# A change to a kernel

A Trainium2 kernel in Tile. Each change is traced through the code before it is run; then its result is given, and at the end why.

## The inputs

From the reference program:

~~~python
kernel_name = 'mk_metaformer_d2_conv_nchw256_4e8ece'
~~~

The reference program's inputs, by name, type and shape:

~~~text
x: float32 [2, 256, 64, 64]
L0_conv_w_qk: float32 [512, 256]
L0_conv_qk_g: float32 [512]
L0_conv_qk_b: float32 [512]
L0_conv_qk_m: float32 [512]
L0_conv_qk_v: float32 [512]
L0_conv_w_v: float32 [256, 256]
L0_conv_v_g: float32 [256]
L0_conv_v_b: float32 [256]
L0_conv_v_m: float32 [256]
L0_conv_v_v: float32 [256]
L0_conv_w_pe: float32 [256, 1, 5, 5]
L0_conv_pe_g: float32 [256]
L0_conv_pe_b: float32 [256]
L0_conv_pe_m: float32 [256]
L0_conv_pe_v: float32 [256]
L0_conv_w_proj: float32 [256, 256]
L0_conv_pr_g: float32 [256]
L0_conv_pr_b: float32 [256]
L0_conv_pr_m: float32 [256]
L0_conv_pr_v: float32 [256]
L0_ffn_U_i: float32 [256, 256]
L0_ffn_V_i: float32 [256, 256]
L0_ffn_b_i: float32 [256]
L0_ffn_U_f: float32 [256, 256]
L0_ffn_V_f: float32 [256, 256]
L0_ffn_b_f: float32 [256]
L0_ffn_U_c: float32 [256, 256]
L0_ffn_V_c: float32 [256, 256]
L0_ffn_b_c: float32 [256]
L0_ffn_U_o: float32 [256, 256]
L0_ffn_V_o: float32 [256, 256]
L0_ffn_b_o: float32 [256]
L1_conv_w_hw: float32 [32, 1, 3, 3]
L1_conv_b_hw: float32 [32]
L1_conv_w_w: float32 [32, 1, 1, 11]
L1_conv_b_w: float32 [32]
L1_conv_w_h: float32 [32, 1, 11, 1]
L1_conv_b_h: float32 [32]
L1_conv_ln_g: float32 [32]
L1_conv_ln_b: float32 [32]
L1_conv_in_proj_w: float32 [128, 32]
L1_conv_conv1d_w: float32 [64, 1, 4]
L1_conv_conv1d_b: float32 [64]
L1_conv_x_proj_w: float32 [34, 64]
L1_conv_dt_proj_w: float32 [64, 2]
L1_conv_dt_proj_b: float32 [64]
L1_conv_A_log: float32 [64, 16]
L1_conv_D: float32 [64]
L1_conv_out_proj_w: float32 [32, 64]
L1_ffn_gate_w: float32 [256, 8]
L1_ffn_gate_b: float32 [8]
L1_ffn_W1: float32 [8, 256, 512]
L1_ffn_b1: float32 [8, 512]
L1_ffn_W2: float32 [8, 512, 256]
L1_ffn_b2: float32 [8, 256]
~~~

## The kernel

This version passes the check below. Parts that the changes do not touch are left out, as marked.

~~~python
from contextlib import ExitStack
import numpy as np
import concourse.bass as bass
import concourse.tile as tile
from concourse import mybir
from concourse.bass import ds
from concourse.masks import make_identity
F32 = mybir.dt.float32
BF16 = mybir.dt.bfloat16
I32 = mybir.dt.int32
AF = mybir.ActivationFunctionType
ALU = mybir.AluOpType
AX = mybir.AxisListType
PSUM = bass.MemoryType.PSUM
P = 128
B, C, HH, WW = 2, 256, 64, 64
N = HH * WW
HEADS, HD, AREA = 8, 32, 4
NA = N // AREA
AROWS = HH // AREA
CH = 64
STEPS = N // CH
WARM = 14
TOL = 2.0**-20
GC, DI, DS, DTR = 32, 64, 16, 2
ML = 1024
E, HID = 8, 512
TB, RB = 512, 256
_WIDTHS = [
    ("qk", 4 * 4), ("v", 4 * 2), ("pe", 4 * 2), ("pr", 4 * 2), ("w_pe", 2 * 25),
    ("ln_g", 1), ("ln_b", 1), ("c1_b", 1), ("dt_b", 1), ("D", 1), ("A_log", DS),
    ("lb", 6),
]
COL, NCOL = {}, 0
for _n, _w in _WIDTHS:
    COL[_n] = slice(NCOL, NCOL + _w)
    NCOL += _w
def window(d, size, lo=0, hi=None):
    hi = size if hi is None else hi
    return max(0, -(lo + d)), min(size, hi - lo - d)
class Shared:
    def __init__(self, tc, ctx, ap):
        nc = tc.nc
        cp = ctx.enter_context(tc.tile_pool(name="shared", bufs=1))
        self.x = cp.tile([P, 2, B, N], F32, name="x")
        self.tok = self.x.rearrange("p c b n -> p (c b n)").rearrange("p (w d) -> p w d", d=C)
        self.prm = cp.tile([P, NCOL], F32, name="prm")
        nc.scalar.dma_start(self.prm, ap["prm"])
        self.ident = cp.tile([P, P], F32, name="ident")
        make_identity(nc, self.ident)
        self.mean_w = cp.tile([P, P], F32, name="mean_w")
        nc.vector.memset(self.mean_w, 1.0 / C)
        self.eps5 = cp.tile([P, 1], F32, name="eps5")
        nc.vector.memset(self.eps5, 1e-5)
        self.eps6 = cp.tile([P, 1], F32, name="eps6")
        nc.vector.memset(self.eps6, 1e-6)
    def col(self, name, i=0, lo=0, hi=P):
        at = COL[name].start + i
        return self.prm[lo:hi, at : at + 1]
def bn_fold(nc, pool, eps, g, b, m, v, name):
    shape = list(g.shape)
    s = pool.tile(shape, F32, name=f"{name}_s")
    t = pool.tile(shape, F32, name=f"{name}_t")
    nc.scalar.activation(s, v, AF.Sqrt, bias=eps)
    nc.vector.reciprocal(s, s)
    nc.vector.tensor_tensor(s, s, g, ALU.mult)
    nc.vector.tensor_tensor(t, m, s, ALU.mult)
    nc.vector.tensor_tensor(t, b, t, ALU.subtract)
    return s, t
def area_attention(tc, sh, ap):
    nc, x = tc.nc, sh.x
    NM, NQ, GH = NA // P, NA // 512, HEADS // 2
    AREAS = [(b, a) for b in range(B) for a in range(AREA)]
    FULL, HALVES = slice(0, NA), [slice(512 * h, 512 * h + 512) for h in range(NQ)]
    with ExitStack() as ctx:
        cp = ctx.enter_context(tc.tile_pool(name="a_const", bufs=1))
        p1 = ctx.enter_context(tc.tile_pool(name="a_1", bufs=1))
# ... lines 78 to 82 left out
        for i, (b, a) in enumerate(AREAS):
            eng = nc.sync if i % 2 == 0 else nc.scalar
            cut = slice(a * NA, (a + 1) * NA)
# ... lines 86 to 97 left out
        held, xns, vhs, vts, qs, ks, kds, mxs, accs, ys, nms = ({} for _ in range(11))
        GROUPS = [(A, c) for A in range(len(AREAS)) for c in range(2)]
        HM = NM // NQ
# ... lines 101 to 117 left out
        def columns_of(half, part):
            return HALVES[half] if part is None else slice(512 * half + 256 * part, 512 * half + 256 * part + 256)
# ... lines 120 to 141 left out
        def mean_of_sum(A, half):
# ... lines 143 to 145 left out
        def variance_of_sum(A, half):
            average([temp("sq0", A)], temp("var", A), half, sh.eps6)
        def centre(A, c, at=FULL):
# ... lines 149 to 151 left out
        def square(A, c, at=FULL):
# ... lines 153 to 155 left out
        def root(A, part, at=FULL):
            n = (at.stop - at.start) // 32
            if part == 0:
                turned = temp("ln_t", A)[:, at]
                mark(nc.vector.transpose(turned, temp("var", A)[:, at]))
                held["turned", at.start] = turned.rearrange("p (k i) -> p k i", i=32)[:, :, 0]
                held["root", at.start] = p1.tile([P, NA // 32], F32, name="root")[:, :n]
            elif part == 3:
                y = held.pop(("root", at.start))
                mark(nc.vector.transpose(
                    temp("ln_r", A)[:, at].rearrange("p (k i) -> p k i", i=32),
                    y.unsqueeze(2).to_broadcast([P, n, 32]),
                ))
            else:
                cut = slice((part - 1) * n // 2, part * n // 2)
                y, t = held["root", at.start][:, cut], held["turned", at.start][:, cut]
                nc.gpsimd.tensor_tensor(y, t, minus_half.to_broadcast([P, n // 2]), ALU.pow)
        def scale(A, c, at=FULL):
# ... lines 174 to 188 left out
        def v_tokens(A, c, half):
# ... lines 190 to 213 left out
        def head(h):
            return slice(HD * h, HD * h + HD)
# ... lines 216 to 246 left out
        def join(G, half, eng=nc.gpsimd):
            nm = nms[G][:, :, :, HM * half : HM * half + HM]
            rest = p1.tile([P, GH, HM], F32, name="rest")
            parts = held["parts"] = p1.tile([P, GH, 3, HM], BF16, name="parts")
            least = nm[:, 0]
            if G == 0:
                nc.vector.tensor_tensor(rest, nm[:, 0], nm[:, 1], ALU.min)
                least = rest
            for i in range(2):
                eng.tensor_copy(parts[:, :, i], least)
                eng.tensor_tensor(rest if i == 0 else parts[:, :, 2], least, parts[:, :, i], ALU.subtract)
                least = rest
# ... lines 259 to 302 left out
        def shift(A, co):
            to = area(A)[:, co]
            nc.scalar.activation(to, to, AF.Identity, bias=t_pr[:, co : co + 1])
        def scores(G, n, m):
            tiles, k = [wide(), wide()], ks[G, m // HM]
            for h in range(GH):
                at = slice(HD * h, HD * h + 3)
# ... lines 310 to 338 left out
        def sums(G, n, exs):
# ... lines 340 to 342 left out
            y, turned, total = ys[GROUPS[G]][:, HALVES[n]], exs[0][:, 0], exs[0][:, 1]
            nc.vector.transpose(turned, ps)
            small = p1.tile([P, 512 // 32], F32, name="small")
            nc.vector.reciprocal(small, turned.rearrange("p (k i) -> p k i", i=32)[:, :, 0])
# ... lines 347 to 350 left out
        with ExitStack() as own:
# ... lines 352 to 361 left out
            def norm(at, half):
# ... lines 363 to 368 left out
                root(0, 0, at)
                root(0, 1, at)
                root(0, 2, at)
                yield
                root(0, 3, at)
# ... lines 374 to 382 left out
            for _ in first:
                pass
            query(0, 0, None, wide()[:, 0])
            key(0, 0, wide()[:, 0])
            next(second)
            maxima(0, 0)
            next(second)
            v_half(0, 0, 0)
            maxima(0, 1)
            v_half(0, 1, 0)
            maxima(0, 2)
            for _ in second:
                pass
            v_tokens(0, 0, 0)
            maxima(0, 3)
            key(0, 1, wide()[:, 0])
            nc.scalar.activation(p1.tile([P, 1], F32, name="idle"), sh.eps5, AF.Exp)
            v_half(0, 0, 1)
            maxima(0, 4)
            v_half(0, 1, 1)
            maxima(0, 5)
            query(1, 0)
            maxima(0, 6)
            key(1, 0)
            maxima(0, 7)
            join(0, 0, nc.vector)
            place(0, 0)
            query(0, 1)
            w_pe = cp.tile([P, 2, 25], F32, name="w_pe")
            for c in range(2):
                every = sh.prm[:, COL["w_pe"]].rearrange("p (c k) -> p c k", c=2)
                nc.vector.tensor_scalar(w_pe[:, c], every[:, c], s_pe[:, c : c + 1], None, ALU.mult)
            early[0] = None
        pe = ctx.enter_context(tc.tile_pool(name="a_ex", bufs=1))
        BEFORE = {2: [(0, place, 1)], 14: [(1, place, 0)]}
        BEFORE_AREA = [{4: [(1, square_sum)], 10: [(1, scale, 1)]}, {}]
        BEHIND = [
            {1: [(1, query, 1)], 11: [(2, key, 1)], 13: [(2, key, 0)], 15: [(2, query, 0)]},
            {
                0: [(1, query, 1, 0)], 4: [(1, query, 1, 1)], 8: [(2, query, 0, 0)], 9: [(2, key, 1)],
                12: [(2, query, 0, 1)], 13: [(2, key, 0)],
            },
        ]
        BEHIND_AREA = [
            {
                0: [(1, mean_of_sum, 1)], 1: [(-1, shift, 0)], 3: [(0, v_tokens, 0, 1)],
                4: [(1, variance_of_sum, 0)], 5: [(1, variance_of_sum, 1), (-1, shift, 1)], 6: [(0, v_tokens, 1, 0)],
                7: [(-1, output, 0, 0)], 8: [(-1, output, 1, 0, 0)], 9: [(-1, output, 0, 1)],
                12: [(-1, output, 1, 0, 1)], 14: [(0, v_tokens, 1, 1)],
            },
            {
                1: [(1, v_half, 0, 0)], 3: [(1, v_half, 1, 0), (2, mean_sum)], 5: [(-1, output, 1, 1)],
                6: [(2, mean_of_sum, 0)], 7: [(1, v_half, 0, 1)], 11: [(1, v_half, 1, 1)],
                15: [(1, v_tokens, 0, 0)],
            },
        ]
        LATE = {11: [(1, join, 0)], 15: [(2, key_difference), (1, join, 1)]}
        LATE_AREA = [
            {
                1: [(1, centre, 0), (1, centre, 1)], 2: [(1, square, 0)], 3: [(1, square, 1)],
                4: [(-1, add_taps, 1)], 5: [(1, root, 0)], 6: [(1, root, 1)], 7: [(1, root, 2)],
                9: [(1, root, 3), (1, scale, 0)],
            },
            {15: [(0, add_taps, 0)]},
        ]
        BEFORE_FIRST = {0: [(1, query, 1)], 5: [(0, place, 1)], 14: [(1, place, 0)]}
        BEHIND_FIRST = {**BEHIND[0], 0: [(1, key, 1)], 1: []}
        BEHIND_AREA_FIRST = {**BEHIND_AREA[0], 0: []}
        LATE_FIRST = {0: [(1, key_difference)], 3: [(0, join, 1)], **LATE}
        AHEAD = {t: [(1, t)] for t in range(16)}
        order = [(0, 8 + i) for i in range(8)] + [(1, i) for i in range(16)]
        AHEAD_FIRST = dict(AHEAD)
        for t in range(16):
            AHEAD_FIRST[t] = [order.pop(0) for _ in range(2 if t < 8 else 1)]
        TAPS = [
            [3, 0, 1, 1, 1, 0, 1, 2, 2, 0, 0, 2, 3, 1, 2, 0],
            [5, 1, 2, 1, 3, 0, 3, 2, 3, 1, 2, 2, 3, 1, 2, 0],
        ]
        TAPS_FIRST = [
            [0, 0, 0, 0, 1, 1, 1, 1, 1, 1, 2, 2, 3, 2, 3, 2],
            [2, 1, 2, 2, 2, 2, 2, 2, 2, 1, 2, 2, 2, 2, 2, 2],
        ]
        def works(G, t, *tables):
            A, c = GROUPS[G]
            mine, around = tables
            plan = [(f, G + k, a, len(GROUPS)) for k, f, *a in mine.get(t, ())]
            plan += [(f, A + k, a, len(AREAS)) for k, f, *a in around.get(t, ())]
            for f, at, a, end in plan:
                if 0 <= at < end:
                    f(at, *a)
        at_end = mybir.DependencyInfo(mybir.DependencyClass.Sync, mybir.DependencyReason.DATA)
        pending, due, total = None, {}, None
        conv = iter(())
        for g in range(16 * len(GROUPS)):
# ... lines 477 to 506 left out
            if t % 2 == 0:
                for _ in range(count):
# ... lines 509 to 512 left out
            if t % 2:
                for _ in range(count):
# ... lines 515 to 524 left out
        for half, at in enumerate(HALVES):
# ... lines 526 to 530 left out
            outs = [wide()[:, 0] for _ in range(2)]
# ... lines 532 to 539 left out
def root_steps(nc, pool, v, shape, eps, name="ir"):
    a, f, t = (pool.tile(shape, F32, name=f"{name}_{n}") for n in "aft")
# ... lines 542 to 550 left out
    for _ in range(3):
# ... lines 552 to 556 left out
def three_parts(nc, pool, rest, name):
    shape = list(rest.shape)
# ... lines 559 to 561 left out
    for i in range(3):
        nc.vector.tensor_copy(part, rest)
        nc.vector.tensor_copy(parts[32 * i : 32 * i + 1], part[32 * i : 32 * i + 1])
        if i < 2:
            nc.vector.tensor_tensor(rest, rest, part, ALU.subtract)
    return parts
def recurrence(tc, sh, ap, mx, chunks):
    nc, x, tok = tc.nc, sh.x, sh.tok
    xn, xrows = mx.xn, mx.xrows
    M, K = B * CH, 4
    AFTER, EARLY = STEPS - 16, 4
    with ExitStack() as ctx:
        cp = ctx.enter_context(tc.tile_pool(name="r_const", bufs=1))
# ... lines 575 to 581 left out
        def powers_of_two():
            for w, gates, factor in ((u, slice(0, 2), 0.5), (v, slice(0, 2), 0.25), (v, slice(2, 3), 0.5)):
# ... lines 584 to 597 left out
        def normalise(tag, steps, again):
            with ExitStack() as own:
                wp = own.enter_context(tc.tile_pool(name=f"r_norm{tag}", bufs=3))
                pt = own.enter_context(tc.tile_pool(name=f"r_psum_t{tag}", bufs=2, space=PSUM))
                pb = own.enter_context(tc.tile_pool(name=f"r_psum_b{tag}", bufs=2, space=PSUM))
                own.enter_context(tc.manual_schedule())
                def turn(j):
# ... lines 605 to 608 left out
                    turned = pt.tile([P, K, C], F32, name="turned")
                    for k in range(K):
                        turn_step(turned[:, k], j + k)
                    nc.scalar.copy(xr, turned)
# ... lines 613 to 638 left out
                for g, j in enumerate(steps):
# ... lines 640 to 643 left out
                    for _ in range(3):
# ... lines 645 to 653 left out
        def run(pool, ps, m, xin, h, hc, houts, beside=None, ahead=None):
# ... lines 655 to 665 left out
            for j, out in enumerate(houts):
# ... lines 667 to 674 left out
                turned = beside.turn(j - 1) if beside is not None and j else None
# ... lines 676 to 691 left out
                if turned is not None:
                    beside.add(j - 1, turned)
# ... lines 694 to 700 left out
        class Ahead:
            def __init__(self, xp, ps):
# ... lines 703 to 706 left out
                self.turned, self.rows, self.xt = [], {}, {}
# ... lines 708 to 710 left out
            def back(self, j):
# ... lines 712 to 716 left out
                for j0 in range(4 * (j - 1), 4 * j, 2) if 0 < j <= AFTER // 4 else ():
# ... lines 718 to 720 left out
                    self.turned.append((j0, two))
# ... lines 722 to 727 left out
            def after(self, j):
# ... lines 729 to 731 left out
                if self.main:
                    if EARLY <= j + 3 < AFTER:
                        self.scale(j + 3)
                    for _ in range(4):
                        next(self.roots, None)
                    return
                for j0, two in self.turned:
# ... lines 739 to 748 left out
                self.turned = []
                if j == 2:
                    self.roots = self.root(0, 8)
                if j == AFTER // 4:
                    self.roots = self.root(8, AFTER)
                    load_tokens()
                for _ in range(3):
# ... lines 756 to 766 left out
            def root(self, j0, j1):
                part, n = slice(j0, j1), j1 - j0
                for y in root_steps(nc, self.xp, self.mv[:, part, 1], [P, n], 1e-5):
                    yield
                nc.vector.tensor_copy(self.inv[:, part], y)
                nc.vector.scalar_tensor_tensor(self.less[:, part], self.mv[:, part, 0], -1.0, y, ALU.mult, ALU.mult)
                yield
        class Beside:
# ... lines 775 to 777 left out
            def turn(self, j):
                turned = self.ps.tile([P, 2, C], F32, name="two", tag="two")[:, 0]
                for c in range(2):
                    nc.tensor.transpose(turned[:, c * P : c * P + P], xs[:, c, j], sh.ident)
                return turned
            def add(self, j, turned):
# ... lines 784 to 786 left out
                nc.vector.scalar_tensor_tensor(tok[:, j], turned, 0.5, tok[:, j], ALU.mult, ALU.add)
                nc.vector.bn_stats(stats, tok[:, j])
                nc.vector.bn_aggr(self.mv[:, j - self.start], stats)
                if j + 1 in self.ends:
                    self.roots.append(self.root(self.start, j + 1, self.mv))
                    self.start = j + 1
            def root(self, j0, j1, mv):
                n, part = j1 - j0, slice(j0, j1)
                if j1 < WW:
                    for y in root_steps(nc, self.pool, mv[:, :n, 1], [P, n], 1e-6):
                        yield
                else:
                    y = self.pool.tile([P, n], F32, name="last")
                    nc.scalar.activation(y, mv[:, :n, 1], AF.Sqrt, bias=sh.eps6)
                    nc.vector.reciprocal(y, y)
                inv = self.pool.tile([P, 8], F32, name="inv", bufs=3)
                nc.vector.tensor_copy(inv[:, :n], y)
                nc.vector.scalar_tensor_tensor(mx.less[:, part], mv[:, :n, 0], -1.0, y, ALU.mult, ALU.mult)
                nc.vector.tensor_scalar(mx.more[:, part], y, 1.0, None, ALU.add)
                self.norms += [(j0 + i, inv[:, i : i + 1]) for i in range(n)]
                yield
# ... lines 808 to 820 left out
            def tick(self, fast=False):
                if self.left:
                    self.add_norm()
                for _ in range(1 + fast):
# ... lines 825 to 827 left out
            def rest(self):
# ... lines 829 to 834 left out
        if chunks:
# ... lines 836 to 862 left out
            beside.rest()
            for i, t in enumerate((h, hc)):
                nc.vector.tensor_tensor(guess[:, i], guess[:, i], t, ALU.subtract)
            for b in range(B):
                last = slice(CH * (b + 1) - 1, CH * (b + 1))
# ... lines 868 to 879 left out
        with ExitStack() as own:
# ... lines 881 to 901 left out
            beside.rest()
# ... lines 903 to 920 left out
class Mixers:
    def __init__(self, tc, ctx, sh, ap, half, xrows):
# ... lines 923 to 925 left out
        cp = ctx.enter_context(tc.tile_pool(name="m_const", bufs=1))
# ... lines 927 to 935 left out
        def load(name, rows=slice(None)):
# ... lines 937 to 939 left out
        self.w_in = w_in = load("w_in", slice(0, BC))
# ... lines 941 to 951 left out
    def begin(self):
# ... lines 953 to 955 left out
        at = 4 * B * DI
# ... lines 957 to 961 left out
        self.rest = free[:96, at : at + 3 * GC]
        nc.sync.dma_start(self.rest, ap["b_conv"].partition_broadcast(96))
    def prepare(self, tp, both):
        nc, sh, BD = self.tc.nc, self.sh, B * DI
        for i in range(2):
            for half in range(2):
                rows = slice(64 * half, 64 * half + 64)
# ... lines 969 to 973 left out
        nc.vector.tensor_copy(self.b_conv, three_parts(nc, tp, self.rest, "bc_parts"))
# ... lines 975 to 991 left out
    def convolutions(self, pool, ps):
# ... lines 993 to 1010 left out
        def along(at, n, w, taps, lo):
            pc = begin(at, n)
            for c in range(n):
                for k in range(taps):
                    for b in range(B):
                        rows = slice(64 * b, 64 * b + 64)
# ... lines 1017 to 1021 left out
        def turn(at):
# ... lines 1023 to 1029 left out
            turned = self.turned = pool.tile([P, 4, P], F32, name="turned")
            return lambda: nc.scalar.copy(turned, pt)
        def across(at, w):
            pcs = [begin(at + 4 * h, 4) for h in range(2)]
            for i in range(4):
                for h in range(2):
                    rows = slice(64 * h, 64 * h + 64)
                    nc.tensor.matmul(
                        pcs[h][:, i], self.turned[rows, i], w[rows, i], start=False, stop=True,
# ... lines 1039 to 1049 left out
        bands = [at for at, _ in pieces if at is not None]
        ready = [fetch(*bands.pop(0))]
        for at, work in pieces:
# ... lines 1053 to 1055 left out
            rest = work(w)
            yield
            rest()
            yield
    def centre(self, pool, lo, hi, wide):
# ... lines 1061 to 1075 left out
        if wide is nc.gpsimd:
            nc.vector.tensor_scalar(v, v, 1.0 / GC, None, ALU.mult)
            *_, v = root_steps(nc, pool, v, few, 1e-5)
# ... lines 1079 to 1084 left out
    def run(self, left, check=None):
# ... lines 1086 to 1089 left out
        with ExitStack() as ctx:
            p1 = ctx.enter_context(tc.tile_pool(name="m_1", bufs=1))
            p2 = ctx.enter_context(tc.tile_pool(name="m_2", bufs=2))
            pt = ctx.enter_context(tc.tile_pool(name="m_t", bufs=1))
# ... lines 1094 to 1102 left out
            def each_half(work):
                for h in range(0, ML, 512):
                    work(slice(h, h + 512))
# ... lines 1106 to 1112 left out
            def line(now, i):
                now["line"] = []
                for h in range(2):
                    part = bank("part")
                    now["line"].append(part)
                    for c in range(4):
                        at = CN * i + 4 * h + c
                        for half in range(2):
                            for b in range(B):
                                r = slice(64 * b, 64 * b + 64)
# ... lines 1123 to 1138 left out
            def gate(now, at):
                pz = now["pz", at.start] = bank("pz")
                to = slice(3 + at.start, 3 + at.stop)
# ... lines 1142 to 1145 left out
            def inner(now, at):
                pu = now["pu", at.start] = bank("pu")
                for k in range(2):
                    to = slice(3 + at.start - 2 * k, 3 + at.stop - 2 * k)
# ... lines 1150 to 1167 left out
            def b_second(now):
                for r in (slice(32, 64), slice(64, 96)):
# ... lines 1170 to 1176 left out
            def absolute(now):
                e, _ = now["e"], now["top"] = temp("e"), temp("top")
# ... lines 1179 to 1207 left out
            parts = [{} for _ in range(N // ML)]
            first = parts[0]
            last = len(parts) - 1
            with ExitStack() as own:
# ... lines 1212 to 1218 left out
                for _ in range(3):
# ... lines 1220 to 1232 left out
                for _ in others:
# ... lines 1234 to 1300 left out
            def put(i, lo, hi):
                y = parts[i]["zs"]
                po = parts[i]["po"] = bank("po").rearrange("p (c w) -> p c w", w=WW)[:, : hi - lo]
                for c in range(lo, hi):
                    for half in range(2):
                        for b in range(B):
                            r = slice(64 * b, 64 * b + 64)
# ... lines 1308 to 1316 left out
            def beside(i, n):
# ... lines 1318 to 1345 left out
                late += {
                    0: [lambda: before_line(new, now["xl"]), lambda: line(new, i + 1)],
                    2: [lambda: inner(new, slice(0, 512))], 3: [lambda: inner(new, slice(512, ML))],
# ... lines 1349 to 1376 left out
            for work in (conv, checks):
                for _ in work:
                    pass
            each_half(lambda at: add(*steps[-2], at))
            for h in range(2):
                at = slice(512 * h, 512 * h + 512)
# ... lines 1383 to 1386 left out
def experts(tc, sh, ap, out, half, left):
    nc, tok = tc.nc, sh.tok
    NH, T, K = HID // P, B * N, TB // P
    NBLK = 2 * T // RB + E - 1
    TILES, J = T // P, RB // P
    OFTEN = 2 * T // RB + E // 2
    NB = NBLK + NBLK % 2
    with ExitStack() as ctx:
        cp = ctx.enter_context(tc.tile_pool(name="e_const", bufs=1))
# ... lines 1396 to 1418 left out
        every = cp.tile([P, P], BF16, name="every")
        nc.vector.memset(every, 1.0)
        going = cp.tile([P, E, TILES], F32, name="going")
        nc.vector.memset(going, 1.0)
        nc.vector.memset(going[:, :, 0:1], 0.0)
        inv = cp.tile([P, TILES], F32, name="inv")
        weights = cp.tile([P, TILES, 2], F32, name="weights")
        by_row = cp.tile([P, TILES // K, K, 2], F32, name="by_row")
        spare = iota("spare", [P, J, NBLK], [[P, J], [RB, NBLK]], base=2 * T + TILES, step=1)
# ... lines 1428 to 1432 left out
        ex = cp.tile([P, TILES, E], F32, name="ex")
        best, total = (cp.tile([P, TILES], F32, name=n) for n in ("best", "total"))
        work = cp.tile([P, 2, TILES], F32, name="work")
        held = ctx.enter_context(ExitStack())
        wp = held.enter_context(tc.tile_pool(name="e_w", bufs=3))
        weights_of = {}
        full = [P, TILES, E]
        def over_experts(t):
            return t.unsqueeze(2).to_broadcast([P, TILES // 2, E])
        def over_tiles(t):
            return t.unsqueeze(1).to_broadcast([P, TILES // 2, E])
        def normalise(p2, logits, halves):
            with ExitStack() as own:
                ps = own.enter_context(tc.tile_pool(name="e_psum_n", bufs=2, space=PSUM))
                pg = own.enter_context(tc.tile_pool(name="e_psum_g", bufs=1, space=PSUM))
                pn = own.enter_context(tc.tile_pool(name="e_n", bufs=2))
                def centre_gate():
                    of_gate = pg.tile([P, 512], F32, name="by_expert", bufs=2)[:, :32]
                    for c in range(2):
                        nc.tensor.matmul(of_gate, sh.mean_w, gate[:, c], start=c == 0, stop=c == 1)
                    for c in range(2):
                        nc.vector.tensor_tensor(gate[:, c], gate[:, c], of_gate, ALU.subtract)
                less = p2.tile([P, TILES], F32, name="less", bufs=1)
                mean, var = (pn.tile([P, TILES], F32, name=n, bufs=1) for n in ("mean", "var"))
                away = pn.tile([P, TILES, 4], F32, name="away", bufs=1)
                def group(g):
                    return slice(g * K, g * K + K)
                def turn(g):
                    turned = ps.tile([P, 2, K, P], F32, name="turned")
                    for c in range(2):
                        for k in range(K):
                            nc.tensor.transpose(turned[:, c, k], tok[:, g * K + k, c * P : c * P + P], sh.ident)
                    nc.scalar.copy(x[:, :, group(g)], turned)
                def measure(g):
                    for t in range(g * K, g * K + K):
                        for c in (0, 1) if t in left else (1,):
                            nc.vector.bn_stats(half[:, t, c], tok[:, t, c * P : c * P + P])
                def root_in(i):
                    at = slice(i * TILES // 2, (i + 1) * TILES // 2)
                    records = half[:, at].rearrange("p t c (i k) -> p t (c i) k", k=3)
                    means, m, a = records[:, :, :, 1], mean[:, at], away[:, at]
                    nc.vector.tensor_reduce(m, means, AX.X, ALU.add)
                    nc.vector.tensor_scalar(m, m, 0.25, None, ALU.mult)
                    nc.vector.tensor_tensor(a, means, m.unsqueeze(2).to_broadcast([P, TILES // 2, 4]), ALU.subtract)
                    nc.vector.tensor_tensor(a, a, a, ALU.mult)
                    nc.vector.scalar_tensor_tensor(a, a, 64.0, records[:, :, :, 2], ALU.mult, ALU.add)
                    nc.vector.tensor_reduce(var[:, at], a, AX.X, ALU.add)
                    nc.scalar.activation(inv[:, at], var[:, at], AF.Sqrt, scale=1.0 / C, bias=sh.eps5)
                def root_out(i):
                    at = slice(i * TILES // 2, (i + 1) * TILES // 2)
                    nc.vector.reciprocal(inv[:, at], inv[:, at])
                    nc.vector.scalar_tensor_tensor(less[:, at], mean[:, at], -1.0, inv[:, at], ALU.mult, ALU.mult)
                def scale(g):
                    xt = p2.tile([P, K, C], F32, name="xt")
                    for k in range(K):
                        t = g * K + k
                        if k == K - 1:
                            nc.gpsimd.tensor_scalar(
                                xt[:, k], tok[:, t], inv[:, t : t + 1], less[:, t : t + 1], ALU.mult, ALU.add
                            )
                        else:
                            nc.scalar.activation(
                                xt[:, k], tok[:, t], AF.Identity, scale=inv[:, t : t + 1], bias=less[:, t : t + 1]
                            )
                    nc.sync.dma_start(rows.rearrange("(p w) d -> p w d", w=TILES)[:, group(g)], xt)
                def gates(q):
                    pe = pg.tile([P, TB], F32, name="by_expert", bufs=2)
                    for c in range(2):
                        for j in range(4):
                            nc.tensor.matmul(
                                pe[32 * j : 32 * j + 32], gate[:, c], x[:, c, group(4 * q + j)],
                                start=c == 0, stop=c == 1, tile_position=(0, 32 * j),
                            )
                    return q, pe
                def take_gates(q, pe):
                    mine = pn.tile([P, TB], F32, name="by_expert_s", bufs=1)
                    nc.vector.tensor_copy(mine, pe)
                    return q, mine
                def turn_gates(q, mine):
                    pt = pg.tile([P, K, P], F32, name="by_token")
                    for k in range(K):
                        nc.tensor.transpose(pt[:, k], mine[:, k * P : k * P + P], sh.ident)
                    nc.vector.tensor_copy(
                        logits[:, 16 * q : 16 * q + 16].rearrange("p (j k) e -> p j k e", k=K),
                        pt.rearrange("p k (j e) -> p j k e", e=32)[:, :, :, :E],
                    )
                nc.scalar.activation(var[:, 0:1], sh.eps5, AF.Sqrt)
                for g in range(TILES // K):
                    turn(g)
                    if g == 4:
                        for i in range(8):
                            measure(i)
                        centre_gate()
                    if g == 5:
                        ready = take_gates(*gates(0))
                        root_in(0)
                        for i in range(8, 10):
                            measure(i)
                    if g == 6:
                        turn_gates(*ready)
                    if g == 7:
                        root_out(0)
                        for i in range(10, 13):
                            measure(i)
                    if g == 9:
                        ready = take_gates(*gates(1))
                        for i in range(13, 16):
                            measure(i)
                    if g == 10:
                        turn_gates(*ready)
                        halves[0]()
                    if g == 13:
                        ready = take_gates(*gates(2))
                        root_in(1)
                last = gates(3)
                turn_gates(*ready)
                ready = take_gates(*last)
                root_out(1)
                turn_gates(*ready)
                for g in range(TILES // K):
                    scale(g)
                halves[1]()
        def choose(p1, logits, half):
            at = slice(half * TILES // 2, (half + 1) * TILES // 2)
            pr, left, *picks = (t[:, at] for t in p1)
            of, first = (work[:, i, at] for i in range(2))
            nc.vector.tensor_tensor(pr, logits[:, at], over_experts(inv[:, at]), ALU.mult)
            nc.vector.tensor_tensor(pr, pr, over_tiles(gate_b), ALU.add)
            nc.vector.tensor_reduce(of, pr, AX.X, ALU.max)
            nc.vector.tensor_tensor(pr, pr, over_experts(of), ALU.subtract)
            for i, pick in enumerate(picks):
                shifted = pr
                if i == 1:
                    shifted = left
                    nc.vector.scalar_tensor_tensor(left, picks[0], -3e38, pr, ALU.mult, ALU.add)
                    nc.vector.tensor_reduce(best[:, at], left, AX.X, ALU.max)
                    nc.vector.tensor_tensor(left, left, over_experts(best[:, at]), ALU.subtract)
                nc.vector.scalar_tensor_tensor(pick, shifted, 0.0, over_tiles(rank), ALU.is_equal, ALU.mult)
                nc.vector.tensor_reduce(first, pick, AX.X, ALU.max)
                nc.vector.tensor_tensor(pick, pick, over_experts(first), ALU.is_equal)
        def exponents(pr):
            nc.scalar.activation(one, going[:, 0, 0:1], AF.Exp)
            nc.scalar.activation(ex, pr, AF.Exp)
            nc.scalar.activation(best, best, AF.Exp)
        def weigh():
            nc.vector.tensor_reduce(total, ex, AX.X, ALU.add)
            nc.vector.reciprocal(total, total)
            nc.vector.tensor_scalar(weights[:, :, 0], total, one, None, ALU.mult)
            nc.vector.tensor_tensor(weights[:, :, 1], best, total, ALU.mult)
            nc.sync.dma_start(by_rows.rearrange("(p w) i -> p w i", w=TILES), weights)
            nc.sync.dma_start(by_row, by_rows.rearrange("(g p k) i -> p g k i", p=P, k=K))
        def gather(dst, table, index):
            nc.gpsimd.indirect_dma_start(
                out=dst, out_offset=None, in_=table, in_offset=bass.IndirectOffsetOnAxis(ap=index, axis=0)
            )
        def fetch_weights(i, extra=None):
            pool = extra if i % 4 == 3 else wp
            weights_of[i] = pool.tile([P, ap["Wall"].shape[1]], F32, name="wt")
            gather(weights_of[i], ap["Wall"], wi[:, i : i + 1])
        def route():
            with ExitStack() as own:
                p1 = own.enter_context(tc.tile_pool(name="e_r1", bufs=1))
                shared = p1.tile([P, NBLK * E], F32, name="logits")
                logits = shared[:, : TILES * E].rearrange("p (t e) -> p t e", e=E)
# ... lines 1597 to 1605 left out
                count = ps.tile([P, E * TILES], F32, name="count")
                rest = ps.tile([P, E * TILES], F32, name="rest")
                turned = both.rearrange("p t e -> p e t")
                for to, lhs in ((count, every), (rest, behind)):
                    nc.tensor.matmul(to.rearrange("p (e t) -> p e t", e=E), lhs, turned, start=True, stop=True)
                upto = p1.tile([P, E, TILES], F32, name="upto")
# ... lines 1612 to 1617 left out
                nc.vector.tensor_scalar(n, upto[:, :, TILES - 1], float(RB - 1), None, ALU.add)
# ... lines 1619 to 1629 left out
                nc.vector.tensor_tensor(at.rearrange("p e t -> p (e t)"), scanned, rest, ALU.add)
                nc.vector.tensor_tensor(at, at, off.unsqueeze(2).to_broadcast([P, E, TILES]), ALU.add)
                at = at.rearrange("p e t -> p t e")
                slots = p1.tile([P, TILES, 2], F32, name="slots")
                for i in range(2):
                    nc.vector.tensor_tensor(picks[i], picks[i], at, ALU.mult)
                    nc.vector.tensor_reduce(slots[:, :, i], picks[i], AX.X, ALU.add)
                whole = p1.tile([P, TILES, 2], I32, name="whole")
                part = p1.tile([P, TILES, 2], I32, name="part")
                hi = p1.tile([P, TILES, 2], BF16, name="hi")
                lo = p1.tile([P, TILES, 2], F32, name="lo")
                nc.vector.tensor_copy(whole, slots)
                nc.vector.tensor_scalar(part, whole, RB.bit_length() - 1, None, ALU.logical_shift_right)
                nc.vector.tensor_copy(hi, part)
                nc.vector.tensor_scalar(part, whole, RB - 1, None, ALU.bitwise_and)
                nc.vector.tensor_copy(lo, part)
                blocks = [P, NBLK, E]
                number = numbers[:, :NBLK]
                past = shared.rearrange("p (n e) -> p n e", e=E)
                nc.vector.tensor_tensor(
                    past, number.unsqueeze(2).to_broadcast(blocks), ends.unsqueeze(1).to_broadcast(blocks), ALU.is_ge
                )
                eb = p1.tile([P, NBLK], F32, name="eb")
                nc.vector.tensor_reduce(eb, past, AX.X, ALU.add)
                nc.vector.tensor_scalar(eb, eb, float(E - 1), float(P), ALU.min, ALU.mult)
                nc.vector.tensor_scalar(eb, eb, me, None, ALU.add)
                nc.vector.tensor_copy(wi, eb)
                nc.vector.tensor_copy(used, ends[0:1, E - 1 : E])
                for i in range(3):
                    fetch_weights(i)
                table = ps.tile([P, J, 512], F32, name="table")
                for t0 in range(0, TILES, K):
                    high = p4.tile([P, K, 2, NB], BF16, name="high")
                    nc.vector.tensor_tensor(
                        high, place[:, :NB].unsqueeze(1).unsqueeze(1).to_broadcast([P, K, 2, NB]),
                        hi[:, t0 : t0 + K].unsqueeze(3).to_broadcast([P, K, 2, NB]), ALU.is_equal,
                    )
                    named = p4.tile([P, K, 2, 2, NB], BF16, name="named")
                    nc.scalar.mul(named[:, :, :, 1], high, me1)
                    for t in range(t0, t0 + K):
                        for i in range(2):
                            nc.scalar.mul(named[:, t - t0, i, 0], high[:, t - t0, i], float(t + TILES * i))
                            low = p4.tile([P, RB], BF16, name="low", bufs=8)
                            nc.vector.tensor_scalar(low, place, lo[:, t, i : i + 1], None, ALU.is_equal)
                            for j in range(J):
                                nc.tensor.matmul(
                                    table[:, j, : 2 * NB], low[:, j * P : j * P + P],
                                    named[:, t - t0, i].rearrange("p k n -> p (k n)"),
                                    start=t == 0 and i == 0, stop=t == TILES - 1 and i == 1,
                                )
                exponents(pr)
                tile_of, inner = (table[:, :, k * NB : k * NB + NBLK] for k in range(2))
                tokens = p1.tile([P, J, NBLK], F32, name="tokens")
                nc.vector.tensor_scalar(tokens, tile_of, float(TILES), float(T - TILES), ALU.is_ge, ALU.mult)
                nc.vector.tensor_tensor(tokens, tokens, tile_of, ALU.add)
                nc.vector.scalar_tensor_tensor(tokens, inner, float(TILES), tokens, ALU.mult, ALU.add)
                empty = p1.tile([P, J, NBLK], F32, name="empty")
                nc.vector.scalar_tensor_tensor(empty, tokens, 0.0, spare, ALU.is_equal, ALU.mult)
                nc.vector.scalar_tensor_tensor(ri, tokens, -float(TILES), empty, ALU.add, ALU.add)
                nc.vector.tensor_scalar(xi, ri, T - 1, None, ALU.bitwise_and)
        puts = []
        landed = mybir.DependencyInfo(mybir.DependencyClass.Sync, mybir.DependencyReason.DATA)
        def run_blocks(lo, hi):
            with ExitStack() as own:
                p2 = own.enter_context(tc.tile_pool(name="e_b2", bufs=2))
                p3 = own.enter_context(tc.tile_pool(name="e_b3", bufs=3))
                ps = own.enter_context(tc.tile_pool(name="e_psum_b", bufs=2, space=PSUM))
                extra = own.enter_context(tc.tile_pool(name="e_w4", bufs=1))
                own.enter_context(tc.manual_schedule())
                fetched = {}
                between = p2.tile([1, 1], F32, name="between", bufs=1)
                def fetch(i):
                    xg = fetched[i] = p3.tile([P, J, C], F32, name="xg")
                    for j in range(J):
                        gather(xg[:, j], rows, xi[:, j, i : i + 1])
                def turn(i):
                    xg, wt = fetched.pop(i), weights_of.pop(i)
                    px = ps.tile([P, 2, RB], F32, name="px")
                    for c in range(2):
                        for j in range(J):
                            nc.tensor.transpose(px[:, c, j * P : j * P + P], xg[:, j, c * P : c * P + P], sh.ident)
                    xt = p2.tile([P, 2, RB], F32, name="xt")
                    nc.vector.tensor_copy(xt, px)
                    return xt, wt
                def up(xt, wt):
                    ph = ps.tile([P, NH, RB], F32, name="ph")
                    act = p2.tile([P, NH, RB], F32, name="act")
                    for hc in range(NH):
                        for c in range(2):
                            at = c * HID + hc * P
                            nc.tensor.matmul(ph[:, hc], wt[:, at : at + P], xt[:, c], start=c == 0, stop=c == 1)
                        at = 2 * HID + NH * C + hc
                        nc.scalar.activation(act[:, hc], ph[:, hc], AF.Gelu, bias=wt[:, at : at + 1])
                        yield act
                def down(i, act, wt, then):
                    py = ps.tile([P, J, C], F32, name="py")
                    for j in range(J):
                        for hc in range(NH):
                            at = 2 * HID + hc * C
                            nc.tensor.matmul(
                                py[:, j], act[:, hc, j * P : j * P + P], wt[:, at : at + C],
                                start=hc == 0, stop=hc == NH - 1,
                            )
                            if hc % 2:
                                yield
                    y = p3.tile([P, J, C], F32, name="y")
                    b2 = wt[:, 2 * HID + NH * C + NH :].unsqueeze(1).to_broadcast([P, J, C])
                    nc.vector.tensor_tensor(y, py, b2, ALU.add)
                    for j in range(J):
                        if j == 1 and then is not None:
                            fetch_weights(then, extra)
                        elif j == 1 or then is None:
                            nc.gpsimd.memset(between, 0.0)
                        put = nc.gpsimd.indirect_dma_start(
                            out=results, out_offset=bass.IndirectOffsetOnAxis(ap=ri[:, j, i : i + 1], axis=0),
                            in_=y[:, j], in_offset=None,
                        ).ins
                        tc.declare_no_dep(put, group="results", reason="different rows")
                        tc.add_to_no_dep_group("results", put)
                        puts.append(put.name)
                for i in range(lo, lo + 2):
                    fetch(i)
                for i in range(lo, lo + 3):
                    if i not in weights_of:
                        fetch_weights(i, extra)
                ready, below = turn(lo), None
                for i in range(lo, hi):
                    then = i + 3 if i + 3 < hi else None
                    if i + 2 < hi:
                        fetch(i + 2)
                    if below is None:
                        below = iter(())
                        if then is not None:
                            fetch_weights(then, extra)
                    else:
                        below = down(*below, then)
                    now, ready = ready, None
                    for hc, act in enumerate(up(*now)):
                        if hc == NH - 1 and i + 1 < hi:
                            ready = turn(i + 1)
                        next(below, None)
                    for _ in below:
                        pass
                    below = i, act, now[1]
                    if i == 8:
                        weigh()
                    if 12 <= i < 12 + 2 * T // TB:
                        lay_out(*divmod(i - 12, 2))
                for _ in down(*below, None):
                    pass
        def lay_out(j, c):
            rows_ = slice(j * TB // WW, (j + 1) * TB // WW)
            nc.vector.tensor_copy(placed[:, c, rows_], x[:, c, :, rows_].rearrange("p w m -> p m w"))
        def combine():
            with ExitStack() as own:
                p2 = own.enter_context(tc.tile_pool(name="e_c2", bufs=3))
                p4 = own.enter_context(tc.tile_pool(name="e_c4", bufs=5))
                ps = own.enter_context(tc.tile_pool(name="e_psum_c", bufs=3, space=PSUM))
                for g in range(T // TB):
                    b, n0 = g * TB // N, g * TB % N
# ... lines 1790 to 1803 left out
                    cut = slice(n0, n0 + TB)
                    res = p2.tile([P, 2, TB], F32, name="res")
                    before = placed[:, :, g * TB // WW : (g + 1) * TB // WW]
                    parts = [slice(0, 2)] if g < T // TB - 1 else [slice(0, 1), slice(1, 2)]
# ... lines 1808 to 1873 left out
def _packed(i):
# ... lines 1875 to 1879 left out
    for n in ("v", "pe", "pr"):
        cols[n] = np.concatenate([_halves(i[f"L0_conv_{n}_{f}"]) for f in "gbmv"], 1)
# ... lines 1882 to 1888 left out
    return np.concatenate([cols[n] for n, _ in _WIDTHS], 1)
# ... lines 1890 to 1929 left out
~~~

## The check

Each version is built for the chip and then run in the instruction-level simulator with its race detector on. The run must end, and the outputs must be finite and agree with the reference within bounds. A version can fail by a data race, a semaphore race, a deadlock, NaN or inf, wrong values, a read of memory that it has not written, or a refusal by the build. The simulator fills memory that was never written with NaN and refuses most reads of bytes that still belong to an earlier tile. Tile gives a tile its slot at its first write; tiles of one tag take their slots in the order in which the code first writes them, while other ready work may be reordered; a deadlock over slots is found when the kernel is built.

## Change 1, to the kernel above

~~~diff
--- before.py
+++ after.py
@@ -1742,7 +1742,7 @@
                             nc.gpsimd.memset(between, 0.0)
                         put = nc.gpsimd.indirect_dma_start(
                             out=results, out_offset=bass.IndirectOffsetOnAxis(ap=ri[:, j, i : i + 1], axis=0),
-                            in_=y[:, j], in_offset=None,
+                            in_=y[:, j], in_offset=None, compute_op=ALU.add,
                         ).ins
                         tc.declare_no_dep(put, group="results", reason="different rows")
                         tc.add_to_no_dep_group("results", put)
~~~

### Trace

1. One hunk, in `run_blocks`, `down`: the scatter `put` of `y[:, j]` into `results` gains `compute_op=ALU.add`. It touches the DRAM buffer `results`, the row indices `ri[:, j, i : i + 1]`, the source tile `y` ([128, 2, 256] F32, tag `y`, 3 slots) and the no-dependency group "results". No shape, pool tag or PSUM bank changes.

2. Is the operand legal for its engine? The issuing engine is `nc.gpsimd`, so descriptors are generated in software. The Trainium skill's DMA page ties per-element accumulate to that path, and it is the only path that has it. Source `y` is F32. The declaration of `results` is in lines left out, so its dtype is not confirmed; the old plain scatter gives no sign of a cast. Nothing printed points to a refusal.

3. What does the new form do to the destination? Before, each put only wrote its 128 rows. Now each put reads its 128 rows of `results`, adds 128 x 256 values, and writes them back. The same page warns that an accumulate reads its destination and writes it later, with nothing holding the bytes in between. Two questions follow: can two puts meet on a row, and what does the first read find?

4. Can two puts meet on a row? `ri` is `tokens - TILES + empty`. With T = 2 * 4096 = 8192, TILES = 64, RB = 256, J = 2 and NBLK = 16384 / 256 + 7 = 71, the table names a filled slot by its tile `t + TILES * i` and its partition. `tokens` holds the combined row, offset by TILES: for the first choice `p * 64 + t + 64`, supplied by `me1` as p + 1, and for the second choice T more. After the subtraction, rows 0 to 16383 are named once each.

5. Empty slots: `tokens` is 0, so `empty` is `spare`, and `ri = spare - 64`. The arguments `[[P, J], [RB, NBLK]], base=2 * T + TILES, step=1` give spare = 16448 + 128 j + 256 n + p, hence rows 16384 + 128 j + 256 n + p. For n = 0, j = 0, p = 0 this is 16384; for n = 70, j = 1, p = 127 it is 34559. All are distinct from one another and from the filled ones. No row repeats within one DMA or across DMAs, so duplicate addends and two open read-modify-writes of one row do not arise.

6. Does `declare_no_dep` now hide a real order? Its reason is "different rows", which step 5 bears out for reads as well as writes. First trip i = 0, j = 0 and j = 1: 256 separate rows. A middle trip at n = 35 and the last at n = 70 are likewise apart. The group hides no overlap between puts. The reader in `combine` sits in omitted lines, and `puts.append(put.name)` is unchanged.

7. What does the first accumulate on a row find? Writers of `results` in the printed lines: only `put` itself. `gather` reads `rows` and `Wall`; `scale` writes `rows`; `weigh` writes `by_rows`. The memset beside the put fills `between`, a [1, 1] SBUF tile, not DRAM. There is no fill of `results` with zero in `route`, `normalise` or `run_blocks`. A plain overwriting scatter needed none. Lines 1396 to 1418 and 1428 to 1432 are left out and could hold its allocation; no initialisation is seen there or assumed.

8. By step 5 no earlier put supplies the old value either. So at trip i = 0, when `down` runs during trip i = 1, the j = 0 put reads 128 rows never written. The simulator fills those with NaN, and NaN + y = NaN. Each later put does the same, up to the last block, and `combine` consumes filled rows to form the output.

9. Other neighbours: `y` still has 3 slots and is still read by the put, so its release waits on the same DMA. The queue order of `fetch_weights`, the `between` memset and the put is unaltered. The `weights_of` traffic does not touch `results`. These places close.

10. Weighing: a race between puts is ruled out by distinct `ri`, and the accumulate is legal on this queue. The certain fault on every schedule is the addition onto unwritten DRAM. It could be reported as an uninitialised read, but the bytes are filled with NaN rather than owned by an earlier tile, so the forecast is that NaN turns up in `results` and then on the way to the output. Only an unseen zero fill would change this.

Verdict before the run: it produces NaN or inf (chance of passing: 5 in 100).

### Result

The version produced NaN or inf.

~~~text
NonfiniteError: results_17914 has 131072 nan elements, 100%
~~~

## Trying a fix

Steps 7 and 8 found it: accumulation starts from unwritten `results`. The message's 131072 elements equal TB * C = 512 * 256, likely one block read in `combine`. The repair must zero all 34560 rows before any put; `ex`, idle until `exponents`, can supply zeros without extra space.

~~~diff
--- before.py
+++ after.py
@@ -1592,4 +1592,13 @@
         def route():
             with ExitStack() as own:
+                nc.vector.memset(ex, 0.0)
+                zeros = ex.rearrange("p t e -> p (t e)")[:, :C].unsqueeze(1)
+                slots_end = 2 * T + NBLK * RB
+                for r in range(0, slots_end, N):
+                    r1 = min(r + N, slots_end)
+                    nc.sync.dma_start(
+                        results[r:r1].rearrange("(n p) d -> p n d", p=P),
+                        zeros.to_broadcast([P, (r1 - r) // P, C]),
+                    )
                 p1 = own.enter_context(tc.tile_pool(name="e_r1", bufs=1))
                 shared = p1.tile([P, NBLK * E], F32, name="logits")
~~~

Nine copies put zero under every row that `ri` can name, so each put adds y to zero. The copies stay outside the group "results", so the puts should still wait for them, and `exponents` waits before it overwrites `ex`. No SBUF is added. The remaining risks are the unseen shape or dtype of `results` and a wait kept only by the first put, which the Pool queue order should extend to the others. Chance of passing: 77 in 100.

The patched version passed the check.

The run confirms that zeroed rows cure the fault with the accumulating put kept; the patched version was not run on a chip. It does not show that "must zero all 34560 rows" holds: filled slots name rows 0 to 16383. That `ex` is idle until `exponents` is a guess where lines of `route` are left out. Given up: the first put waits for the fill, and `exponents` waits for copies reading `ex`.

## Why change 1 failed

An accumulating put needs a defined old value in every row whose sum is used. The Trainium skill's DMA page supplies the rule: such a DMA reads its destination and writes it later. Before the change, plain overwriting was what made an unfilled `results` safe.

On a chip (not run) the put would add to whatever bytes the DRAM held, so results would be right only if those happened to be zero. The harm is real.

The trace in hindsight. The forecast was right, and steps 7 and 8 decided it. Recounted: `NBLK` = 64 + 7 = 71; `spare` starts at 16384 + 64 = 16448; the last empty row is 16448 + 128 + 17920 + 127 - 64 = 34559.

Step 4 rested on `me1` holding p + 1, and step 7 on the omitted lines hiding no zero fill. The all-NaN result settles the second for the rows reported, and the pass of the patched version agrees with it. Step 2 left the dtype of `results` open; the build accepted the operand. The pass also agrees with steps 4 and 5 on distinct rows, but does not test the empty rows by value as far as the printed lines show. The message does not show which access was caught.

To carry over. When a plain scatter or store gains an accumulate operator, look for the write that gives every destination row whose sum is used its intended starting value, and that lands before the first put into that row; a buffer that was only ever overwritten usually has none.
